# Attention phase: projection of the second head group and part of the second-half score maxima moved into the prologue, with the step plan of the first group rebalanced

A Trainium2 kernel in raw Bass, reviewed for correctness before it was run.

## The reference

~~~python
import numpy as np
import jax
import jax.numpy as jnp
def _softmax(x, axis=-1):
    return jax.nn.softmax(x, axis=axis)
def _gelu(x):
    return jax.nn.gelu(x, approximate=True)
def _silu(x):
    return jax.nn.silu(x)
def _sigmoid(x):
    return jax.nn.sigmoid(x)
def _layernorm(x, axis=-1, eps=1e-05):
    m = jnp.mean(x, axis=axis, keepdims=True)
    v = jnp.var(x, axis=axis, keepdims=True)
    return (x - m) / jnp.sqrt(v + eps)
def _scatter_add(tgt, idx, src, axis=0):
    return tgt.at[idx].add(src)
def _segment_sum(src, seg, n):
    return jax.ops.segment_sum(src, seg, n)
kernel_name = 'mk_cond_seq_d1_seqx_r4_e9ce3f'
def setup_inputs(seed: int=0):
    np.random.seed(seed)
    _w = jnp.asarray
    def _rec_inputs():
        import jax
        import jax.numpy as jnp
        _rk = jax.random.key(seed)
        x = 1.648e-05 + 1 * jax.random.normal(jax.random.fold_in(_rk, 1), (2, 1024, 288), jnp.float32)
        _lenS = 1024 - jax.random.randint(jax.random.fold_in(_rk, 7), (2,), 0, max(1, 1024 // 4) + 1, jnp.int32)
        _lenS2 = 1024 - jax.random.randint(jax.random.fold_in(_rk, 8), (2,), 0, max(1, 1024 // 4) + 1, jnp.int32)
        cond_1152 = 0.00914911 + 1.00357 * jax.random.normal(jax.random.fold_in(_rk, 11), (2, 288), jnp.float32)
        return (x, cond_1152)
    x, cond_1152 = _rec_inputs()
    def _L0_cond_setup():
        import jax, jax.numpy as jnp
        import numpy as np
        NUM_HEADS = 16
        NUM_EXPERTS = 4
        TOP_K = 2
        LN_EPS = 1e-06
        def _ln(h):
            mu = jnp.mean(h, axis=-1, keepdims=True)
            var = jnp.var(h, axis=-1, keepdims=True)
            return (h - mu) * jax.lax.rsqrt(var + LN_EPS)
        def _modulate(h, shift, scale):
            return h * (1.0 + scale[:, None, :]) + shift[:, None, :]
        key = jax.random.key(seed)
        ks = jax.random.split(key, 12)
        B, N, C = (8, 256, 288)
        H = 4 * C
        E = NUM_EXPERTS
        s = 0.02
        return {'x': jax.random.normal(ks[0], (B, N, C), jnp.float32), 'c': jax.random.normal(ks[1], (B, C), jnp.float32), 'w_adaln': jax.random.normal(ks[2], (C, 6 * C), jnp.float32) * s, 'b_adaln': jnp.zeros((6 * C,), jnp.float32), 'w_qkv': jax.random.normal(ks[3], (C, 3 * C), jnp.float32) * s, 'b_qkv': jnp.zeros((3 * C,), jnp.float32), 'w_proj': jax.random.normal(ks[4], (C, C), jnp.float32) * s, 'b_proj': jnp.zeros((C,), jnp.float32), 'w_gate': jax.random.normal(ks[5], (C, E), jnp.float32) * s, 'w1': jax.random.normal(ks[6], (E, C, H), jnp.float32) * s, 'b1': jnp.zeros((E, H), jnp.float32), 'w2': jax.random.normal(ks[7], (E, H, C), jnp.float32) * s, 'b2': jnp.zeros((E, C), jnp.float32)}
    _L0_cond_all = _L0_cond_setup()
    _L0_cond_in = {k: v for k, v in _L0_cond_all.items() if k in ('w_adaln', 'b_adaln', 'w_qkv', 'b_qkv', 'w_proj', 'b_proj', 'w_gate', 'w1', 'b1', 'w2', 'b2')}
    del _L0_cond_all
    return {'x': x, 'cond_1152': cond_1152, 'L0_cond_w_adaln': _L0_cond_in['w_adaln'], 'L0_cond_b_adaln': _L0_cond_in['b_adaln'], 'L0_cond_w_qkv': _L0_cond_in['w_qkv'], 'L0_cond_b_qkv': _L0_cond_in['b_qkv'], 'L0_cond_w_proj': _L0_cond_in['w_proj'], 'L0_cond_b_proj': _L0_cond_in['b_proj'], 'L0_cond_w_gate': _L0_cond_in['w_gate'], 'L0_cond_w1': _L0_cond_in['w1'], 'L0_cond_b1': _L0_cond_in['b1'], 'L0_cond_w2': _L0_cond_in['w2'], 'L0_cond_b2': _L0_cond_in['b2']}
def reference(x, cond_1152, L0_cond_w_adaln, L0_cond_b_adaln, L0_cond_w_qkv, L0_cond_b_qkv, L0_cond_w_proj, L0_cond_b_proj, L0_cond_w_gate, L0_cond_w1, L0_cond_b1, L0_cond_w2, L0_cond_b2):
    import jax
    import jax.numpy as jnp
    def _L0_cond_ref(x, c, w_adaln, b_adaln, w_qkv, b_qkv, w_proj, b_proj, w_gate, w1, b1, w2, b2):
        import jax, jax.numpy as jnp
        import numpy as np
        NUM_HEADS = 16
        NUM_EXPERTS = 4
        TOP_K = 2
        LN_EPS = 1e-06
        def _ln(h):
            mu = jnp.mean(h, axis=-1, keepdims=True)
            var = jnp.var(h, axis=-1, keepdims=True)
            return (h - mu) * jax.lax.rsqrt(var + LN_EPS)
        def _modulate(h, shift, scale):
            return h * (1.0 + scale[:, None, :]) + shift[:, None, :]
        B, N, C = x.shape
        nh = NUM_HEADS
        hd = C // nh
        mod = jax.nn.silu(c) @ w_adaln + b_adaln
        sh_msa, sc_msa, g_msa, sh_mlp, sc_mlp, g_mlp = jnp.split(mod, 6, axis=-1)
        h = _modulate(_ln(x), sh_msa, sc_msa)
        qkv = (h @ w_qkv + b_qkv).reshape(B, N, 3, nh, hd).transpose(2, 0, 3, 1, 4)
        q, k, v = (qkv[0], qkv[1], qkv[2])
        attn = jax.nn.softmax(jnp.einsum('bhqd,bhkd->bhqk', q, k) * hd ** (-0.5), axis=-1)
        o = jnp.einsum('bhqk,bhkd->bhqd', attn, v).transpose(0, 2, 1, 3).reshape(B, N, C)
        o = o @ w_proj + b_proj
        x = x + g_msa[:, None, :] * o
        xn = _modulate(_ln(x), sh_mlp, sc_mlp)
        xf = xn.reshape(-1, C)
        gate_logits = xf @ w_gate
        topk_logits, topk_idx = jax.lax.top_k(gate_logits, TOP_K)
        gates = jax.nn.softmax(topk_logits, axis=-1)
        cw = jnp.sum(jax.nn.one_hot(topk_idx, NUM_EXPERTS, dtype=xf.dtype) * gates[..., None], axis=1)
        hmid = jax.nn.gelu(jnp.einsum('tc,ech->eth', xf, w1) + b1[:, None, :], approximate=True)
        eo = jnp.einsum('eth,ehc->etc', hmid, w2) + b2[:, None, :]
        moe = jnp.einsum('te,etc->tc', cw, eo).reshape(B, N, C)
        return x + g_mlp[:, None, :] * moe
    x = _L0_cond_ref(x, cond_1152, L0_cond_w_adaln, L0_cond_b_adaln, L0_cond_w_qkv, L0_cond_b_qkv, L0_cond_w_proj, L0_cond_b_proj, L0_cond_w_gate, L0_cond_w1, L0_cond_b1, L0_cond_w2, L0_cond_b2)
    return x
_drawn_inputs = setup_inputs
def setup_inputs(seed=0):
    import zlib
    import numpy as np
    out = dict(_drawn_inputs(seed))
    spreads = {'L0_cond_b_adaln': (0.0, 0.428),
     'L0_cond_b_qkv': (0.0, 0.8),
     'L0_cond_b_proj': (0.0, 0.339),
     'L0_cond_b1': (0.0, 0.8),
     'L0_cond_b2': (0.0, 0.525)}
    factors = {'L0_cond_w_qkv': 8.0,
     'L0_cond_w_proj': 5.351,
     'L0_cond_w_gate': 2.874,
     'L0_cond_w1': 2.695}
    for name, (base, spread) in spreads.items():
        noise = np.random.default_rng([zlib.crc32(name.encode()), seed]).standard_normal(out[name].shape)
        drawn = base * np.exp(spread * noise) if base else spread * noise
        out[name] = jnp.asarray(drawn.astype(out[name].dtype))
    for name, factor in factors.items():
        out[name] = (out[name] * factor).astype(out[name].dtype)
    return out
~~~

## The kernel before

This version passed the check below.

Parts that the change does not touch are left out, as marked.

~~~python
from contextlib import ExitStack
import concourse.bass as bass
from concourse import mybir
ALU = mybir.AluOpType
ACT = mybir.ActivationFunctionType
AX = mybir.AxisListType
F32 = mybir.dt.float32
F32R = mybir.dt.float32r
P = 128
B, N, C = 2, 1024, 288
T = B * N
NT = T // P
NH, HD = 16, 18
HP = 32
HA = HD + 1
GH = 4
NG = NH // GH
GG = B * NG
GC = GH * HD
HALF = N // 2
KT = N // P
QT = HALF // P
MOD = 6 * C
NE, H = 4, 1152
HT = H // P
CH = 512
NCH = T // CH
TCH = CH // P
REM = C - 2 * P
LN_EPS = 1e-6
SCALE = HD ** -0.5
SH_MSA, SC_MSA = 0, C
G_MSA, SH_MLP, SC_MLP, G_MLP = 0, C, 2 * C, 3 * C
PRODUCTS = [(0, 0, 0, 0), (0, 1, 0, 1), (0, 2, 0, 2), (0, 0, 1, 0), (0, 1, 1, 1), (1, 0, 0, 0), (1, 1, 0, 1)]
def f32(ap):
    return ap.bitcast(F32)
def split_weights(eng, hi, lo, raw, done):
# ... lines 38 to 40 left out
    eng.tensor_tensor(lo, raw[:, 0:2], f32(hi[:, 0:2]), ALU.subtract).then_inc(done[0], 1)
    for i, q in enumerate((1, 3)):
        s = slice(q * HP, q * HP + REM)
        eng.wait_ge(done[0], n + 2 + i)
# ... lines 45 to 50 left out
LOADS = 5
# ... lines 52 to 58 left out
def build_kernel(nc, x, cond, w_adaln, b_adaln, w_qkv, b_qkv, w_proj, b_proj, w_gate, w1, b1, w2, b2, out):
    outer = ExitStack()
    def sb(stack, name, shape, dt=F32):
        return stack.enter_context(nc.sbuf_tensor(name, shape, dt))
    def pb(stack, name, shape, dt=F32):
        return stack.enter_context(nc.psum_tensor(name, shape, dt))
    def sem(stack, name):
        return stack.enter_context(nc.semaphore(name))
    o_dram = nc.dram_tensor("o_scratch", (GG, 2, P, QT * GC), F32, kind="Internal").ap()
# ... lines 68 to 98 left out
def split_group_weights(eng, wqk, g):
# ... lines 100 to 106 left out
    eng.tensor_tensor(lo, raw[:, 0:4], f32(hi[:, 0:4]), ALU.subtract).then_inc(w_split, 1)
    for i, q in enumerate((1, 3)):
        r = slice(q * HP, q * HP + REM)
        eng.wait_ge(w_split, 4 * g + 2 + i)
        eng.tensor_tensor(hi[r, 4:6], raw[r, 4:6], f32(hi[r, 4:6]), ALU.subtract).then_inc(w_split, 1)
    eng.wait_ge(w_split, 4 * g + 4)
def setup(nc, sb, pb, sem, xt, cond, w_adaln, b_adaln, w_qkv, b_qkv, x_hi, x_lo, mod_late, ident, half_neg, v_aug,
          wqk):
    ctx = ExitStack()
    KC, KN = 96, 3
    wqk_raw, wqk_hi, wqk_lo, bqk, w_ld, _, bias_ld = wqk
    with ctx:
# ... lines 119 to 168 left out
        MOD_BLOCKS = [(b, j) for b in range(B) for j in (1, 0)] + [(b, j) for b in range(B) for j in range(2, 6)]
        EARLY = 2 * C
        block = ctx.enter_context(nc.Block())
        @block.sync
        def _(sp):
            for b in range(B):
                sp.dma_start(cond_t[:, :, b], cond[b].rearrange("(k p) -> p k", p=KC)).then_inc(cond_ld, 16)
            for part, cols in enumerate((slice(0, EARLY), slice(EARLY, MOD))):
                sp.dma_start(wa[0:KC, :, cols], w_adaln[:, cols].rearrange("(k p) n -> p k n", p=KC))\
                  .then_inc(wa_ld[part], 16)
# ... lines 179 to 246 left out
            dve.wait_ge(silu_step, 2)
            nc.vector.tensor_tensor(silu[:], cond_t[:], sig[:], ALU.mult).then_inc(silu_step, 1)
            dve.wait_ge(silu_step, 3)
            for k in range(KN):
                nc.vector.tensor_copy(silu_b[0:KC, k], silu[:, k].unsqueeze(2).broadcast_to([KC, B, P]))\
                  .then_inc(silu_ok, 1)
            def moments(b):
                for t in range(b * KT, (b + 1) * KT):
                    dve.wait_ge(x_ld[t // 4], 16)
                    nc.vector.bn_stats(stats[:, t], x_in[:, t]).then_inc(stat_ok, 1)
                for t in range(b * KT, (b + 1) * KT):
                    dve.wait_ge(stat_ok, t + 1)
                    nc.vector.bn_aggr(mv[:, t], stats[:, t]).then_inc(mv_ok, 1)
                s = slice(b * KT, (b + 1) * KT)
                dve.wait_ge(mv_ok, (b + 1) * KT)
                nc.vector.tensor_scalar(veps[:, s], mv[:, s, 1], LN_EPS, None, ALU.add).then_inc(veps_ok, 1)
            def shifts(b):
                s = slice(b * KT, (b + 1) * KT)
                dve.wait_ge(rstd_ok, b + 1)
                nc.vector.tensor_tensor(shift[:, s], mv[:, s, 0], rstd[:, s], ALU.mult).then_inc(shift_ok, 1)
                dve.wait_ge(shift_ok, 2 * b + 1)
                nc.vector.tensor_scalar(shift[:, s], shift[:, s], -1.0, None, ALU.mult).then_inc(shift_ok, 1)
            def modulation(i):
                b, j = MOD_BLOCKS[i]
                dve.wait_ge(mod_mm, i + 1)
                dst = mod_early[:, b, j * C:(j + 1) * C] if j < 2 else mod_late[:, b, (j - 2) * C:(j - 1) * C]
                nc.vector.tensor_scalar(dst, mod_ps[i % 3][:, 0:C], 1.0 if j in (1, 4) else 0.0, None, ALU.add)\
                  .then_inc(mod_ok, 1)
            moments(0)
            shifts(0)
            for i in range(2 * B):
                modulation(i)
            moments(1)
            shifts(1)
            dve.wait_ge(mod_ok, 2 * B)
            dve.wait_ge(bv_ld, 16)
            def scale(t):
                dve.wait_ge(xn_ok, t + 1)
                if t >= 2:
                    dve.wait_ge(h_ok, t - 1)
                nc.vector.tensor_tensor(xm[:, t % 2], xn[:, t % 2], mod_early[:, t // KT, SC_MSA:SC_MSA + C],
                                        ALU.mult).then_inc(xm_ok, 1)
            def low_parts(t):
                s = slice(t * P, (t + 1) * P)
                dve.wait_ge(hi_ok, t + 1)
                nc.vector.tensor_tensor(x_lo[:, :, s], t_ps[t % 3][:, 0:2], f32(x_hi[:, 0:2, s]), ALU.subtract)
                nc.vector.tensor_tensor(x_hi[2 * HP:P, 2, s], t_ps[t % 3][2 * HP:P, 2], f32(x_hi[2 * HP:P, 2, s]),
                                        ALU.subtract).then_inc(lo_ok, 1)
            def values(t):
                dve.wait_ge(v_mm, t + 1)
                nc.vector.tensor_tensor(v_aug[:, t, :, 0:HD], v_ps[t % 2][:, 0:C].rearrange("p (h d) -> p h d", d=HD),
                                        bv[:].rearrange("p (h d) -> p h d", d=HD), ALU.add).then_inc(v_ok, 1)
            def late_modulation(r):
                if 2 * B + r < len(MOD_BLOCKS):
                    modulation(2 * B + r)
            rounds((8, values), (6, low_parts), (1, scale), extra=late_modulation)
        @block.tensor
        def _(pe):
            def modulation(i):
                b, j = MOD_BLOCKS[i]
                if i in (0, 2 * B):
                    pe.wait_ge(wa_ld[i // (2 * B)], 32)
                if i >= 3:
                    pe.wait_ge(mod_ok, i - 2)
                for k in range(KN):
                    rows = slice(0, KC + (k == KN - 1))
                    mm = nc.tensor.matmul(mod_ps[i % 3][:, 0:C], silu_b[rows, k, b], wa[rows, k, j * C:(j + 1) * C],
                                          start=(k == 0), stop=(k == KN - 1))
                mm.then_inc(mod_mm, 1)
            pe.wait_ge(silu_ok, KN + 1)
            for i in range(2 * B):
                modulation(i)
            pe.wait_ge(const_ok, 3)
            pe.wait_ge(wv_ok, 4)
            def transposes(t):
                pe.wait_ge(rem_ok, t + 1)
                if t >= 3:
                    pe.wait_ge(lo_ok, t - 2)
                for k in range(3):
                    mm = nc.tensor.transpose(t_ps[t % 3][:, k], h[:, t % 4, k * P:(k + 1) * P], ident[:])
                mm.then_inc(t_ok, 1)
            def values(t):
                pe.wait_ge(lo_ok, t + 1)
                if t >= 2:
                    pe.wait_ge(v_ok, t - 1)
                for i, (xs, xk, ws, wk) in enumerate(PRODUCTS):
                    mm = nc.tensor.matmul(v_ps[t % 2][:, 0:C], (x_hi, x_lo)[xs][:, xk, t * P:(t + 1) * P],
                                          (wv_hi, wv_lo)[ws][:, wk], start=(i == 0), stop=(i == 6))
                mm.then_inc(v_mm, 1)
            def late_modulation(r):
                if 2 * B + r < len(MOD_BLOCKS):
                    modulation(2 * B + r)
            rounds((7, values), (4, transposes), extra=late_modulation)
STEPS = 2 * KT
MAXIMA = GH * QT
LATE = 4
def plan(g):
    tiles, proj, rows, outs = ([[] for _ in range(STEPS)] for _ in range(4))
    def spread(group, first_tile, first_step, counts):
        for st, n in enumerate(counts, first_step):
            tiles[st] += [(group, first_tile + i) for i in range(n)]
            first_tile += n
    if g == 0:
        spread(0, MAXIMA, 0, (3, 3, 3, 3, 2, 2))
        spread(1, 0, 7, (3, 3, 4, 4, 4, 3, 3, 2, 2))
        rows[5], rows[11], outs[12] = [(0, 1)], [(1, 0)], [(0, 0)]
        for u, st in enumerate((0, 1, 2, 3)):
            proj[st] = [(1, u)]
        for u, st in enumerate((9, 10, 13, 14)):
            proj[st] = [(2, u)]
    else:
        outs[1], outs[11], rows[2] = [(g - 1, 1)], [(g, 0)], [(g, 1)]
        spread(g, 2 * MAXIMA - LATE, 0, (2, 2))
        if g + 1 < GG:
            spread(g + 1, 0, 2, (2, 2, 2, 2, 2, 2, 2, 2, 2, 2, 2, 2, 2, 2))
            rows[10] = [(g + 1, 0)]
        if g + 2 < GG:
            for u, st in enumerate((4, 6, 8, 13)):
                proj[st] = [(g + 2, u)]
    return tiles, proj, rows, outs
def attention(nc, sb, pb, sem, w_qkv, x_hi, x_lo, ident, v_aug, wqk, o_dram):
    ctx = ExitStack()
    with ctx:
        wqk_raw, wqk_hi, wqk_lo, bqk, w_ld, w_split, bias_ld = wqk
        proj_f = sb(ctx, "proj_f", [P, 2, HALF])
        parts = sb(ctx, "parts", [P, 4, 2, HALF], F32R)
        Q_LO, Q_HI, K_HI, K_LO = range(4)
        rows_dram = nc.dram_tensor("rows_scratch", (GG, 2, 2, GH * QT, P), F32, kind="Internal").ap()
        stack = [sb(ctx, f"stack{i}", [3 * HP, GH, 2, 2, HALF], F32R) for i in range(2)]
        negmax = sb(ctx, "negmax", [P, 2, 2, GH * QT])
        rows_hi = sb(ctx, "rows_hi", [GH * QT, 2, P], F32R)
        rows_lo = sb(ctx, "rows_lo", [GH * QT, 2, P], F32R)
        probs = sb(ctx, "probs", [P, 2, GH, HALF])
        o_sb = sb(ctx, "o_sb", [P, 2, HALF])
        rsum = sb(ctx, "rsum", [P, 2, QT * GH])
        o_norm = sb(ctx, "o_norm", [P, 2, QT * GH, HD])
        s_ps = [pb(ctx, f"s_ps{i}", [P, HALF]) for i in range(2)]
        m_ps = [pb(ctx, f"m_ps{i}", [P, N]) for i in range(2)]
        o_ps = pb(ctx, "o_ps", [P, HALF])
        misc = pb(ctx, "misc", [P, HALF])
        zero_ok = sem(ctx, "zero_ok")
        proj_mm = sem(ctx, "proj_mm")
        proj_ok = sem(ctx, "proj_ok")
        parts_ok = sem(ctx, "parts_ok")
        stack_ld = [sem(ctx, f"stack_ld{h}") for h in range(GH)]
        max_mm = sem(ctx, "max_mm")
        max_free = sem(ctx, "max_free")
        rows_mm = sem(ctx, "rows_mm")
        rows_step = sem(ctx, "rows_step")
        rows_ld = [sem(ctx, f"rows_ld{i}") for i in range(2)]
        rows_st = [sem(ctx, f"rows_st{i}") for i in range(2)]
        score_mm = sem(ctx, "score_mm")
        exp_free = sem(ctx, "exp_free")
        pv_free = sem(ctx, "pv_free")
        o_evac = sem(ctx, "o_evac")
        out_mm = sem(ctx, "out_mm")
        rsum_ok = sem(ctx, "rsum_ok")
        out_ok = sem(ctx, "out_ok")
        out_st = [sem(ctx, f"out_st{i}") for i in range(2)]
        block = ctx.enter_context(nc.Block())
        def low_part(eng, g, u):
            n = 4 * g + u
            half, a = u // 2, u % 2
            eng.wait_ge(proj_ok, n + 1)
            eng.tensor_tensor(parts[:, (Q_LO, K_LO)[a], half], proj_f[:, u % 2], f32(parts[:, (Q_HI, K_HI)[a], half]),
                              ALU.subtract).then_inc(parts_ok, 1)
        def max_tile(m):
            return m // MAXIMA, (m // QT) % GH, m % QT
        @block.sync
        def _(sp):
            def load_w(g):
                if g < GG:
                    sp.wait_ge(w_split, 4 * g)
                    load_group_weights(sp, w_qkv, wqk_raw, w_ld, g)
            def load_stack(g):
                s = g % 2
                sp.wait_ge(parts_ok, 4 * (g + 1))
                if g >= 2:
                    sp.wait_ge(score_mm, 64 * (g - 1))
                n = HP if g < 2 else HA
                for h in range(GH):
                    for q, kinds in enumerate((slice(Q_HI, K_HI + 1), slice(Q_HI, K_LO + 1, 2), slice(Q_LO, K_HI + 1, 2))):
                        sp.dma_start(f32(stack[s][q * HP:q * HP + n, h]).rearrange("p a b n -> p a (b n)"),
                                     f32(parts[h * HP:h * HP + n, kinds]).rearrange("p a b n -> p a (b n)"))\
                          .then_inc(stack_ld[h], 16)
            def load_rows_of_max(g, half):
                n, s = 2 * g + half, g % 2
                sp.wait_ge(rows_step, 2 * (n + 1))
                for part, rows in enumerate((rows_hi, rows_lo)):
                    sp.dma_start(rows_dram[g, half, part], f32(rows[:, half])).then_inc(rows_st[half], 16)
                sp.wait_ge(rows_st[half], 32 * (g + 1))
                for part, q in enumerate((0, 2)):
                    sp.dma_start(f32(stack[s][q * HP + HD:q * HP + HA, :, 0, half]),
                                 rows_dram[g, half, part].rearrange("(a h t) n -> a h (t n)", a=1, h=GH))\
                      .then_inc(rows_ld[half], 16)
            def store(g, half):
                n = 2 * g + half
                sp.wait_ge(out_ok, n + 1)
                sp.dma_start(o_dram[g, half], o_norm[:, half].rearrange("p t d -> p (t d)")).then_inc(out_st[half], 16)
            load_w(1)
            load_stack(0)
            load_rows_of_max(0, 0)
            for g in range(GG):
                if g + 1 < GG:
                    load_stack(g + 1)
                if g == 0:
                    load_rows_of_max(0, 1)
                    load_w(2)
                else:
                    load_rows_of_max(g, 1)
                    store(g - 1, 1)
                if g + 1 < GG:
                    load_rows_of_max(g + 1, 0)
                store(g, 0)
                load_w(g + 3)
            store(GG - 1, 1)
            for half in range(2):
                sp.wait_ge(out_st[half], 16 * GG)
        @block.gpsimd
        def _(pool):
            def split_w(g):
                if g < GG:
                    pool.wait_ge(proj_mm, 4 * g)
                    split_group_weights(pool, wqk, g)
            split_w(1)
            for g in range(GG):
                for st in range(STEPS):
                    for unit in plan(g)[1][st]:
                        low_part(pool, *unit)
                        if unit[1] == 3:
                            split_w(unit[0] + 1)
        @block.scalar
        def _(act):
            act.sem_inc(exp_free, 2)
            act.wait_ge(bias_ld, 16 * 16)
            def project_high(g, u):
                half, a = u // 2, u % 2
                act.wait_ge(proj_mm, 4 * g + u + 1)
                if u == 0:
                    for h in range(GH):
                        act.wait_ge(stack_ld[h], 48 * g)
                nc.scalar.activation(parts[:, (Q_HI, K_HI)[a], half], misc[:], ACT.Identity, bias=bqk[:, g, a:a + 1])
            def project(g, u):
                n, a = 4 * g + u, u % 2
                if n >= 2:
                    act.wait_ge(parts_ok, n - 1)
                nc.scalar.activation(proj_f[:, u % 2], misc[:], ACT.Identity, bias=bqk[:, g, a:a + 1])\
                  .then_inc(proj_ok, 1)
            def out_of_bank(g, half):
                n = 2 * g + half
                act.wait_ge(pv_free, 2 + 16 * g + KT * (half + 1))
                if n >= 2:
                    act.wait_ge(out_mm, n - 1)
                nc.scalar.copy(o_sb[:, half], o_ps[:]).then_inc(o_evac, 1)
            for u in range(4):
                project_high(0, u)
                project(0, u)
            for g in range(GG):
                for st in range(STEPS):
                    units = plan(g)[1][st - 1] if st >= 1 else []
                    for unit in units:
                        project_high(*unit)
                    for h in range(GH):
                        n = 64 * g + 4 * st + h
                        if h == 1:
                            for unit in units:
                                project(*unit)
                        if h == 2:
                            if st == 0 and g >= 1:
                                out_of_bank(g - 1, 1)
                            if st == KT:
                                out_of_bank(g, 0)
                        act.wait_ge(score_mm, n + 1)
                        if h == 0:
                            act.wait_ge(pv_free, 16 * g + st + 1)
                        nc.scalar.activation(probs[:, st % 2, h], s_ps[h % 2][:], ACT.Exp, scale=SCALE)\
                          .then_inc(exp_free, 1)
            out_of_bank(GG - 1, 1)
        @block.vector
        def _(dve):
            nc.vector.memset(o_ps[:], 0.0).then_inc(zero_ok, 1)
            dve.sem_inc(max_free, 2)
            def maximum(g, m):
                half = m // 16
                n = 32 * g + m
                dve.wait_ge(max_mm, n + 1)
                nc.vector.tensor_reduce(negmax[:, half, g % 2, m % 16:m % 16 + 1],
                                        m_ps[m % 2][:], AX.X, ALU.max, negate=True).then_inc(max_free, 1)
            def rows(g, half):
                n = 2 * g + half
                dve.wait_ge(rows_mm, n + 1)
                if g >= 1:
                    dve.wait_ge(rows_ld[half], 32 * g)
                nc.vector.tensor_copy(rows_hi[:, half], misc[0:GH * QT, 0:P]).then_inc(rows_step, 1)
                dve.wait_ge(rows_step, 2 * n + 1)
                nc.vector.tensor_tensor(rows_lo[:, half], misc[0:GH * QT, 0:P], f32(rows_hi[:, half]),
                                        ALU.subtract).then_inc(rows_step, 1)
            def normalise(g, half):
                n = 2 * g + half
                o = misc[:].rearrange("p (t c) -> p t c", c=HP)
                dve.wait_ge(out_mm, n + 1)
                nc.vector.reciprocal(rsum[:, half], o[:, :, HD]).then_inc(rsum_ok, 1)
                dve.wait_ge(rsum_ok, n + 1)
                if g >= 1:
                    dve.wait_ge(out_st[half], 16 * g)
                nc.vector.tensor_tensor(o_norm[:, half], o[:, :, 0:HD],
                                        rsum[:, half].unsqueeze(2).broadcast_to([P, QT * GH, HD]),
                                        ALU.mult).then_inc(out_ok, 1)
            for u in range(4):
                low_part(dve, 0, u)
            for m in range(MAXIMA):
                maximum(0, m)
            rows(0, 0)
            for g in range(GG):
                for tiles, _, row_turns, out_turns in zip(*plan(g)):
                    for tile in tiles:
                        maximum(*tile)
                    for turn in row_turns:
                        rows(*turn)
                    for turn in out_turns:
                        normalise(*turn)
            normalise(GG - 1, 1)
        @block.tensor
        def _(pe):
            pe.sem_inc(pv_free, 2)
            last_use = [None]
            def take_misc(next_use):
                if last_use[0] is not None:
                    s, v = last_use[0]
                    pe.wait_ge(s, v)
                last_use[0] = next_use
            def project(g, u):
                half, a = u // 2, u % 2
                take_misc((proj_ok, 4 * g + u + 1))
                if u == 0:
                    pe.wait_ge(w_split, 4 * (g + 1))
                tok = (g // NG) * N + half * HALF
                for i, (xs, xk, ws, wk) in enumerate(PRODUCTS):
                    w = (wqk_hi, wqk_lo)[ws][:, wk, a].rearrange("p h d -> p (h d)")
                    mm = nc.tensor.matmul(misc[:], w, (x_hi, x_lo)[xs][:, xk, tok:tok + HALF],
                                          start=(i == 0), stop=(i == 6))
                mm.then_inc(proj_mm, 1)
            def maximum(g, m):
                half, h, qt = max_tile(m)
                n, s = 32 * g + m, g % 2
                if half == 0 and qt == 0:
                    pe.wait_ge(stack_ld[h], 48 * (g + 1))
                pe.wait_ge(max_free, n + 1)
                for kh in range(2):
                    mm = nc.tensor.matmul(m_ps[m % 2][:, kh * HALF:(kh + 1) * HALF],
                                          stack[s][:, h, 0, half, qt * P:(qt + 1) * P], stack[s][:, h, 1, kh],
                                          start=True, stop=True)
                mm.then_inc(max_mm, 1)
            def rows(g, half):
                n = 2 * g + half
                take_misc((rows_step, 2 * (n + 1)))
                pe.wait_ge(max_free, 2 + 32 * g + 16 * (half + 1))
                nc.tensor.transpose(misc[0:GH * QT, 0:P], negmax[:, half, g % 2], ident[:]).then_inc(rows_mm, 1)
            def outputs(g, half):
                n = 2 * g + half
                take_misc((out_ok, n + 1))
                pe.wait_ge(o_evac, n + 1)
                for t in range(QT):
                    mm = nc.tensor.transpose(misc[:, t * P:(t + 1) * P], o_sb[:, half, t * P:(t + 1) * P], ident[:])
                mm.then_inc(out_mm, 1)
            def scores(g, st, heads):
                half, kt, s = st // KT, st % KT, g % 2
                if kt == 0:
                    pe.wait_ge(rows_ld[half], 32 * (g + 1))
                for h in heads:
                    n = 64 * g + 4 * st + h
                    pe.wait_ge(exp_free, n + 1)
                    nc.tensor.matmul(s_ps[h % 2][:], stack[s][:, h, 1, kt // QT, (kt % QT) * P:(kt % QT + 1) * P],
                                     stack[s][:, h, 0, half], start=True, stop=True).then_inc(score_mm, 1)
            def values(g, st):
                half, kt = st // KT, st % KT
                pe.wait_ge(exp_free, 2 + 64 * g + 4 * (st + 1))
                if kt == 0:
                    n = 2 * g + half
                    if isinstance(n, int) and n == 0:
                        pe.wait_ge(zero_ok, 1)
                    else:
                        pe.wait_ge(o_evac, n)
                tile = (g // NG) * KT + kt
                for h in range(GH):
                    mm = nc.tensor.matmul(o_ps[h * HP:h * HP + HA], v_aug[:, tile, (g % NG) * GH + h],
                                          probs[:, st % 2, h], start=(kt == 0), stop=(kt == KT - 1))
                mm.then_inc(pv_free, 1)
            for u in range(4):
                project(0, u)
            for m in range(MAXIMA):
                maximum(0, m)
            rows(0, 0)
            for g in range(GG):
                for st, (tiles, units, row_turns, out_turns) in enumerate(zip(*plan(g))):
                    scores(g, st, (0,))
                    for tile in tiles[:1]:
                        maximum(*tile)
                    scores(g, st, (1,))
                    if st >= 1:
                        values(g, st - 1)
                    elif g >= 1:
                        values(g - 1, STEPS - 1)
                    scores(g, st, (2,))
                    for tile in tiles[1:2]:
                        maximum(*tile)
                    scores(g, st, (3,))
                    for tile in tiles[2:]:
                        maximum(*tile)
                    for turn in row_turns:
                        rows(*turn)
                    for turn in out_turns:
                        outputs(*turn)
                    for unit in units:
                        project(*unit)
            values(GG - 1, STEPS - 1)
            outputs(GG - 1, 1)
def experts(nc, sb, pb, sem, xt, ot, o_dram, w_proj, b_proj, w_gate, w1, b1, w2, b2, x_hi, x_lo, mod_late, ident,
            half_neg):
    ctx = ExitStack()
    PIECE = 3 * P
    PIECES = 6
    x1_dram = nc.dram_tensor("x1_scratch", (P, NT, C), F32, kind="Internal").ap()
    with ctx:
        w1_hi = [sb(ctx, "w1_hi0", [P, 3, H], F32R)]
        w1_lo = [sb(ctx, "w1_lo0", [P, 2, H], F32R)]
        w2_hi = [sb(ctx, "w2_hi0", [P, HT, C], F32R)]
        w2_lo = [sb(ctx, "w2_lo0", [P, HT, C], F32R)]
        w_raw = sb(ctx, "w_raw", [P, 2, 3, PIECE])
        b1c = sb(ctx, "b1c", [P, NE, HT])
        b2b = sb(ctx, "b2b", [P, NE, C])
        cw = sb(ctx, "cw", [P, NT, NE])
        piece_ld = [sem(ctx, f"piece_ld{i}") for i in range(2)]
        piece_hi = sem(ctx, "piece_hi")
        piece_step = sem(ctx, "piece_step")
        piece_ok = sem(ctx, "piece_ok")
        b1_ld = sem(ctx, "b1_ld")
        b2_ld = sem(ctx, "b2_ld")
        def load_piece(eng, e, i):
            n = PIECES * e + i
            buf = w_raw[:, i % 2]
            if n >= 2:
                eng.wait_ge(piece_ok, n - 1)
            if i < 3:
                c = slice(i * PIECE, (i + 1) * PIECE)
                eng.dma_start(buf[:, 0:2], w1[e, 0:2 * P, c].rearrange("(k p) n -> p k n", p=P))\
                   .then_inc(piece_ld[i % 2], 16)
                for q in range(4):
                    eng.dma_start(buf[q * HP:q * HP + REM, 2], w1[e, 2 * P:C, c]).then_inc(piece_ld[i % 2], 16)
            else:
                r = slice((i - 3) * PIECE, (i - 2) * PIECE)
                eng.dma_start(buf[:, :, 0:C], w2[e, r].rearrange("(k p) n -> p k n", p=P))\
                   .then_inc(piece_ld[i % 2], 16)
        def piece(e, i):
            if i < 3:
                c = slice(i * PIECE, (i + 1) * PIECE)
                return w_raw[:, i % 2], w1_hi[e % 2][:, :, c], w1_lo[e % 2][:, :, c]
            r = slice(3 * (i - 3), 3 * (i - 2))
            return w_raw[:, i % 2, :, 0:C], w2_hi[e % 2][:, r], w2_lo[e % 2][:, r]
        def high_piece(copy, eng, e, i):
            loads = (LOADS, 2 * LOADS, 2 * LOADS + 1) if i % 2 == 0 else (LOADS, LOADS + 1, LOADS + 2)
            eng.wait_ge(piece_ld[i % 2], 16 * (loads[2] * e + loads[i // 2]))
            raw, hi, _ = piece(e, i)
            copy(hi, raw).then_inc(piece_hi, 1)
        def low_piece(pool, e, i):
            pool.wait_ge(piece_hi, PIECES * e + i + 1)
            raw, hi, lo = piece(e, i)
            if i >= 3:
                nc.gpsimd.tensor_tensor(lo, raw, f32(hi), ALU.subtract).then_inc(piece_ok, 1)
                return
            steps = 6 * e + 2 * i
            nc.gpsimd.tensor_tensor(lo, raw[:, 0:2], f32(hi[:, 0:2]), ALU.subtract).then_inc(piece_step, 1)
            pool.wait_ge(piece_step, steps + 1)
            nc.gpsimd.tensor_tensor(hi[HP:2 * HP, 2], raw[HP:2 * HP, 2], f32(hi[HP:2 * HP, 2]), ALU.subtract)\
              .then_inc(piece_step, 1)
            pool.wait_ge(piece_step, steps + 2)
            nc.gpsimd.tensor_tensor(hi[3 * HP:P, 2], raw[3 * HP:P, 2], f32(hi[3 * HP:P, 2]), ALU.subtract)\
              .then_inc(piece_ok, 1)
            pool.wait_ge(piece_ok, PIECES * e + i + 1)
        between(nc, sb, pb, sem, xt, o_dram, w_proj, b_proj, w_gate, b1, b2, x_hi, x_lo, mod_late, ident, half_neg,
                x1_dram, b1c, b2b, cw, b1_ld, b2_ld, load_piece, high_piece, low_piece, PIECES)
        w1_hi.append(sb(ctx, "w1_hi1", [P, 3, H], F32R))
        w1_lo.append(sb(ctx, "w1_lo1", [P, 2, H], F32R))
        w2_hi.append(sb(ctx, "w2_hi1", [P, HT, C], F32R))
        w2_lo.append(sb(ctx, "w2_lo1", [P, HT, C], F32R))
        mixture(nc, sb, pb, sem, ot, x_hi, x_lo, mod_late, x1_dram, w1_hi, w1_lo, w2_hi, w2_lo, b1c, b2b, cw,
                b1_ld, b2_ld, piece_ok, load_piece, high_piece, low_piece, PIECES)
def between(nc, sb, pb, sem, xt, o_dram, w_proj, b_proj, w_gate, b1, b2, x_hi, x_lo, mod_late, ident, half_neg,
            x1_dram, b1c, b2b, cw, b1_ld, b2_ld, load_piece, high_piece, low_piece, PIECES):
    ctx = ExitStack()
    with ctx:
# ... lines 738 to 877 left out
        def _(dve):
# ... lines 879 to 932 left out
            pairs = [(i, j) for i in range(NE) for j in range(i + 1, NE)]
            for n, (i, j) in enumerate(pairs):
                then(nc.vector.tensor_tensor(ge[:, n], logits[:, :, i], logits[:, :, j], ALU.is_ge))
                then(nc.vector.tensor_tensor(rank[:, :, j], rank[:, :, j], ge[:, n], ALU.add))
# ... lines 937 to 947 left out
        def _(pe):
            def attn_transposes(t):
# ... lines 950 to 954 left out
                mm.then_inc(to_mm, 1)
            def project(t):
                pe.wait_ge(olo_ok, t + 1)
                if t == 0:
                    pe.wait_ge(wp_ok, 4)
                if t >= 2:
                    pe.wait_ge(gy_ok, t - 1)
                for i, (xs, xk, ws, wk) in enumerate(PRODUCTS):
                    mm = nc.tensor.matmul(y_ps[t % 2][:, 0:C], (ot_hi, ot_lo)[xs][:, t % 3, xk], (wp_hi, wp_lo)[ws][:, wk],
                                          start=(i == 0), stop=(i == 6))
# ... lines 965 to 972 left out
            def gate(t):
                pe.wait_ge(lo_ok, t + 1)
                if t == 0:
                    pe.wait_ge(wg_ok, 4)
                for i, (xs, xk, ws, wk) in enumerate(PRODUCTS):
                    mm = nc.tensor.matmul(gate_ps[:, t], (x_hi, x_lo)[xs][:, xk, t * P:(t + 1) * P],
                                          (wg_hi, wg_lo)[ws][:, wk], start=(i == 0), stop=(i == 6))
                mm.then_inc(gate_mm, 1)
            rounds((16, gate), (13, x_transposes), (4, project), (1, attn_transposes))
def mixture(nc, sb, pb, sem, ot, x_hi, x_lo, mod_late, x1_dram, w1_hi, w1_lo, w2_hi, w2_lo, b1c, b2b, cw,
            b1_ld, b2_ld, piece_ok, load_piece, high_piece, low_piece, PIECES):
    ctx = ExitStack()
    RING = 3
    LAG = 2
    assert HT % RING == 0
    with ctx:
# ... lines 989 to 1110 left out
        def _(pe):
            pe.sem_inc(down_mm, RING)
            for e in range(NE):
                pe.wait_ge(piece_ok, PIECES * (e + 1))
                def chunk(c, n, e=e):
                    w1s, w2s = (w1_hi[e % 2], w1_lo[e % 2]), (w2_hi[e % 2], w2_lo[e % 2])
                    def up(ht):
                        k = n * HT + ht
                        pe.wait_ge(gelu_ok, k + 1)
                        for i, (xs, xk, ws, wk) in enumerate(PRODUCTS):
                            mm = nc.tensor.matmul(h_ps[ht % RING][:], w1s[ws][:, wk, ht * P:(ht + 1) * P],
                                                  (x_hi, x_lo)[xs][:, xk, bass.ds(c * CH, CH)],
                                                  start=(i == 0), stop=(i == 6))
                        mm.then_inc(up_mm, 1)
                    def down(ht):
                        k = n * HT + ht
                        pe.wait_ge(split_ok, RING + k + 1)
                        for t in range(TCH):
                            if ht == 0:
                                pe.wait_ge(part_ok, n * TCH + t + 1)
                            s = slice(t * P, (t + 1) * P)
                            for i, (hs, ws) in enumerate(((hid_hi, 0), (hid_hi, 1), (hid_lo, 0))):
                                mm = nc.tensor.matmul(y_ps[t][:, 0:C], hs[:, ht % RING, s], w2s[ws][:, ht],
                                                      start=(ht == 0 and i == 0), stop=(ht == HT - 1 and i == 2))
# ... lines 1135 to 1142 left out
_INS = ["x", "cond_1152", "L0_cond_w_adaln", "L0_cond_b_adaln", "L0_cond_w_qkv", "L0_cond_b_qkv", "L0_cond_w_proj",
        "L0_cond_b_proj", "L0_cond_w_gate", "L0_cond_w1", "L0_cond_b1", "L0_cond_w2", "L0_cond_b2"]
def kernel(**inputs):
# ... lines 1146 to 1150 left out
    for name in _INS:
        a = np.ascontiguousarray(inputs[name])
        arrays[f"in_{name}"] = a
        args.append(nc.dram_tensor(f"in_{name}", a.shape, mybir.dt.from_np(a.dtype), kind="ExternalInput").ap())
    out = nc.dram_tensor("out", (B, N, C), F32, kind="ExternalOutput").ap()
# ... lines 1156 to 1159 left out
~~~

## The change

The change shortens the first attention group by moving work out of its sixteen steps. Group 1's four Q/K projections are interleaved with the first sixteen maxima, and eight more maxima (`AHEAD = 24`) run before the step loop. With that work gone, group 0's plan spreads the remaining maxima more evenly and brings forward the row transposes, the first output and the projections of group 2. The engine prologues on TensorE, ScalarE, VectorE and GpSimd are extended to match.

~~~diff
--- before.py
+++ after.py
@@ -339,21 +339,20 @@
             rounds((7, values), (4, transposes), extra=late_modulation)
 STEPS = 2 * KT
 MAXIMA = GH * QT
 LATE = 4
+AHEAD = 24
 def plan(g):
     tiles, proj, rows, outs = ([[] for _ in range(STEPS)] for _ in range(4))
     def spread(group, first_tile, first_step, counts):
         for st, n in enumerate(counts, first_step):
             tiles[st] += [(group, first_tile + i) for i in range(n)]
             first_tile += n
     if g == 0:
-        spread(0, MAXIMA, 0, (3, 3, 3, 3, 2, 2))
-        spread(1, 0, 7, (3, 3, 4, 4, 4, 3, 3, 2, 2))
-        rows[5], rows[11], outs[12] = [(0, 1)], [(1, 0)], [(0, 0)]
-        for u, st in enumerate((0, 1, 2, 3)):
-            proj[st] = [(1, u)]
-        for u, st in enumerate((9, 10, 13, 14)):
+        spread(0, AHEAD, 0, (2, 2, 2, 2))
+        spread(1, 0, 5, (3, 3, 3, 3, 3, 3, 2, 2, 2, 2, 2))
+        rows[4], rows[10], outs[11] = [(0, 1)], [(1, 0)], [(0, 0)]
+        for u, st in enumerate((1, 3, 6, 8)):
             proj[st] = [(2, u)]
     else:
         outs[1], outs[11], rows[2] = [(g - 1, 1)], [(g, 0)], [(g, 1)]
         spread(g, 2 * MAXIMA - LATE, 0, (2, 2))
@@ -468,8 +467,11 @@
                 if g < GG:
                     pool.wait_ge(proj_mm, 4 * g)
                     split_group_weights(pool, wqk, g)
             split_w(1)
+            for u in range(4):
+                low_part(pool, 1, u)
+            split_w(2)
             for g in range(GG):
                 for st in range(STEPS):
                     for unit in plan(g)[1][st]:
                         low_part(pool, *unit)
@@ -497,11 +499,11 @@
                 act.wait_ge(pv_free, 2 + 16 * g + KT * (half + 1))
                 if n >= 2:
                     act.wait_ge(out_mm, n - 1)
                 nc.scalar.copy(o_sb[:, half], o_ps[:]).then_inc(o_evac, 1)
-            for u in range(4):
-                project_high(0, u)
-                project(0, u)
+            for g, u in [(g, u) for g in range(2) for u in range(4)]:
+                project_high(g, u)
+                project(g, u)
             for g in range(GG):
                 for st in range(STEPS):
                     units = plan(g)[1][st - 1] if st >= 1 else []
                     for unit in units:
@@ -556,8 +558,10 @@
                 low_part(dve, 0, u)
             for m in range(MAXIMA):
                 maximum(0, m)
             rows(0, 0)
+            for m in range(MAXIMA, AHEAD):
+                maximum(0, m)
             for g in range(GG):
                 for tiles, _, row_turns, out_turns in zip(*plan(g)):
                     for tile in tiles:
                         maximum(*tile)
@@ -635,9 +639,13 @@
             for u in range(4):
                 project(0, u)
             for m in range(MAXIMA):
                 maximum(0, m)
+                if m % 4 == 3:
+                    project(1, m // 4)
             rows(0, 0)
+            for m in range(MAXIMA, AHEAD):
+                maximum(0, m)
             for g in range(GG):
                 for st, (tiles, units, row_turns, out_turns) in enumerate(zip(*plan(g))):
                     scores(g, st, (0,))
                     for tile in tiles[:1]:
~~~

## The check

The check is the build for the chip, then a run in the instruction-level simulator with its race detector on. The run must end, and the outputs must be finite and agree with the reference within bounds. The ways it can end:

A. it passes
B. a data race: two accesses to the same memory (SBUF, PSUM or DRAM) that nothing orders, a PSUM bank conflict among them
C. a semaphore race: a wait that different increments can meet, or an increment or clear that is not ordered with a wait and can change what the wait sees
D. deadlock or hang: instructions wait on each other for ever, whether the build finds the cycle, the simulator stops, or the run times out
E. NaN or inf turns up in an output or on the way
F. wrong values: finite, but they differ from the reference by more than the check allows
G. a read of memory that was never written or still holds another tile's data, or an access out of bounds
H. the build refuses the kernel: no space, an operand or instruction that the hardware rules do not allow, or a check of the builder such as low-precision accumulation
I. the chip stops the program with an error

## The review, before the run

**Plan contents.** Group 0 now has tiles 24..31 in steps 0-3. Group 1's tiles 0..27 run in steps 5-15 (6×3 + 5×2 = 28). The remaining four still come from `spread(g, 2 * MAXIMA - LATE, 0, (2, 2))`. Row turn (0,1) at step 4 follows tile 31. Row turn (1,0) at step 10 follows 18 tiles and needs 16. Counts are safe.

**Prologue maxima.** PE and DVE both run tiles 0..15, `rows(0, 0)`, then 16..23. `max_free` starts at 2 and gains one per reduce, so the two `m_ps` buffers alternate as before. Tiles 16..23 read half 1 of `stack[0]`. `load_rows_of_max(0, 0)` writes half 0 only. Safe.

**`misc` bank.** The PE chain is proj_ok 1..8, then rows_step 2, proj_ok 9 and 10, rows_step 4, proj_ok 11 and 12, rows_step 6, out_ok 1. Each `take_misc` waits on the last reader of the previous use. Safe.

**`parts` and `proj_f` for group 1.**
- `project_high(1, 0)` waits `stack_ld[h] >= 48`, so group 0's stack copies have read `parts`. Those copies need only `parts_ok >= 4`, from DVE's four `low_part` calls.
- ACT's `project(1, 2)` needs `parts_ok >= 5`. GpSimd supplies it with `low_part(pool, 1, 0)` after `proj_ok >= 5`. No cycle.
- `load_stack(1)` needs `parts_ok >= 8`, which the prologue reaches.

**Group 1 weights.** PE's `project(1, 0)` waits `w_split >= 8`. SP issues `load_w(1)` first, and `split_w(1)` waits `proj_mm >= 4`. This is satisfiable.

**Group 2 weights: the least trusted place.** The plan now puts `proj[st] = [(2, u)]` at steps 1, 3, 6 and 8. Previously they were at 9, 10, 13 and 14. In PE's `project(2, 0)`, `if u == 0: pe.wait_ge(w_split, 4 * (g + 1))` means `w_split >= 12`.

Only GpSimd's `split_w(2)` takes the count from 8 to 12. It moved into the prologue, but it still needs group 2's raw weights in `wqk_raw`. That buffer is refilled group by group: `load_w` waits `w_split >= 4 * g` before overwriting it.

SP's program was not changed. Its order is `load_w(1)`, `load_stack(0)`, `load_rows_of_max(0, 0)`, `load_stack(1)`, `load_rows_of_max(0, 1)`, `load_w(2)`. With g = 0 and half = 1, `load_rows_of_max` has n = 1 and executes `sp.wait_ge(rows_step, 2 * (n + 1))`, so `rows_step >= 4`.

At that moment `rows_step` is 2, from `rows(0, 0)`. The next two increments come from DVE's `rows(0, 1)`, which waits `rows_mm >= 2`. PE produces that in `rows(0, 1)`, planned at step 4 by `rows[4]`.

The wait chain is:
- PE, group 0 step 1, stopped in `project(2, 0)` on `w_split >= 12` (value 8).
- GpSimd, stopped in `split_w(2)` on the load of group 2.
- SP, stopped in `load_rows_of_max(0, 1)` on `rows_step >= 4`, with `load_w(2)` behind it.
- DVE's `rows(0, 1)`, which needs the PE transpose from step 4, after step 1 in PE's in-order stream.

This is a closed cycle. ACT joins it at step 2, where `project_high(2, 0)` waits `proj_mm >= 9` (value 8). In the old plan rows (0,1) sat at step 5 and project (2,0) at step 9, so SP always passed to `load_w(2)` in time.

The left-out lines of `split_group_weights` could open the cycle only by not waiting for the load. The version before would then have raced on `wqk_raw`, and it passed.

**Later groups.** For g ≥ 1 the plan is unchanged: rows (g,1) at step 2 precede projections at step 4. `load_w(3)` follows `store(0, 0)`, whose output moved to step 11 of group 0. Project (3,0) is in group 1. No second cycle was found.

**Numerics, shapes and space.** Operands, dtypes and allocations are untouched. The work is only reordered, and no unordered access was found before the stall.

Chances: A 3%, B 2%, C 1%, D 92%, E 0.5%, F 0.5%, G 0.5%, H 0.3%, I 0.2%.

Forecast: D.

## The result

The version deadlocked.

~~~text
DeadlockException: Deadlock detected!
simulate(): machine quiescent with 58 timeline(s) still parked — deadlock:
  core 0 I-1127: parked on SemWait { wait: SyncWait { sync_type: semaphore, id: 100, ant_name: Some("w_ld"), wait_mode: sem_ge_imm, wait_value: Some(288), wait_reg: None }, receive_overhead_ns: 35 }
  core 0 I-1129: parked on DeviceAcquire { device: Engine { engine: Pool, component: WAIT_STAGE }, role: OTHER, parts: DeviceParts { mask: 65535, mode: 0 } }
  core 0 I-1131: parked on DeviceAcquire { device: Engine { engine: Pool, component: WAIT_STAGE }, role: OTHER, parts: DeviceParts { mask: 65535, mode: 0 } }
  core 0 I-1133: parked on DeviceAcquire { device: Engine { engine: Pool, component: WAIT_STAGE }, role: OTHER, parts: DeviceParts { mask: 65535, mode: 0 } }
  core 0 I-1135: parked on DeviceAcquire { device: Engine { engine: Pool, component: WAIT_STAGE }, role: OTHER, parts: DeviceParts { mask: 65535, mode: 0 } }
  core 0 I-1296: parked on SemWait { wait: SyncWait { sync_type: semaphore, id: 136, ant_name: Some("proj_mm"), wait_mode: sem_ge_imm, wait_value: Some(9), wait_reg: None }, receive_overhead_ns: 4 }
  core 0 I-2666: parked on SemWait { wait: SyncWait { sync_type: semaphore, id: 143, ant_name: Some("max_mm"), wait_mode: sem_ge_imm, wait_value: Some(29), wait_reg: None }, receive_overhead_ns: 7 }
  core 0 I-2668: parked on DeviceAcquire { device: Engine { engine: DVE, component: WAIT_STAGE }, role: OTHER, parts: DeviceParts { mask: 65535, mode: 0 } }
  core 0 I-2670: parked on DeviceAcquire { device: Engine { engine: DVE, component: WAIT_STAGE }, role: OTHER, parts: DeviceParts { mask: 65535, mode: 0 } }
  core 0 I-2672: parked on DeviceAcquire { device: Engine { engine: DVE, component: WAIT_STAGE }, role: OTHER, parts: DeviceParts { mask: 65535, mode: 0 } }
  core 0 I-2674: parked on DeviceAcquire { device: Engine { engine: DVE, component: WAIT_STAGE }, role: OTHER, parts: DeviceParts { mask: 65535, mode: 0 } }
  core 0 I-2676: parked on DeviceAcquire { device: Engine { engine: DVE, component: WAIT_STAGE }, role: OTHER, parts: DeviceParts { mask: 65535, mode: 0 } }
  core 0 I-2678: parked on DeviceAcquire { device: Engine { engine: DVE, component: WAIT_STAGE }, role: OTHER, parts: DeviceParts { mask: 65535, mode: 0 } }
  core 0 I-2680: parked on DeviceAcquire { device: Engine { engine: DVE, component: WAIT_STAGE }, role: OTHER, parts: DeviceParts { mask: 65535, mode: 0 } }
  core 0 I-2682: parked on DeviceAcquire { device: Engine { engine: DVE, component: WAIT_STAGE }, role: OTHER, parts: DeviceParts { mask: 65535, mode: 0 } }
[cut]
~~~

## The repair

A later version passed the same check. Against the failing version:

~~~diff
--- before.py
+++ after.py
@@ -438,25 +438,25 @@
                     sp.dma_start(f32(stack[s][q * HP + HD:q * HP + HA, :, 0, half]),
                                  rows_dram[g, half, part].rearrange("(a h t) n -> a h (t n)", a=1, h=GH))\
                       .then_inc(rows_ld[half], 16)
             def store(g, half):
                 n = 2 * g + half
                 sp.wait_ge(out_ok, n + 1)
                 sp.dma_start(o_dram[g, half], o_norm[:, half].rearrange("p t d -> p (t d)")).then_inc(out_st[half], 16)
             load_w(1)
             load_stack(0)
+            load_w(2)
             load_rows_of_max(0, 0)
             for g in range(GG):
                 if g + 1 < GG:
                     load_stack(g + 1)
                 if g == 0:
                     load_rows_of_max(0, 1)
-                    load_w(2)
                 else:
                     load_rows_of_max(g, 1)
                     store(g - 1, 1)
                 if g + 1 < GG:
                     load_rows_of_max(g + 1, 0)
                 store(g, 0)
                 load_w(g + 3)
             store(GG - 1, 1)
             for half in range(2):
~~~

## Which parts matter

Each of these was run through the same check:

- only the part of the repair at lines 447 to 447 (from `load_rows_of_max(0, 0)`) of the failing version: failed with a data race ("RaceCondition: Single-core race (core 0) / WRITE(wqk_raw) without proper synchronization with prior op READ(wqk_raw) which is Pool instruction #55, but this WRITE is only synchronized with Pool instructions through #52. The current op is SDMA packets on HWDGE queue of SP (qSPDynamicHW) engines 0,1,2,3,4,5,6,7,8,9,10,11,12,13,14,15 (#87 on engine 0). / Prior Instruction I-1152 :  PL TensorCopy wait:S[w_ld]>=384 out=[dt.float32r@wqk_hi_set:[[768, 128], [32, 24], [1, 18]]] in=[dt.float32@wqk_raw_set:[[432, 128], [1, 432]]]  update:S[w_split]++1")
- only the part of the repair at lines 453 to 453 (from `load_w(2)`) of the failing version: deadlocked, as before

## Why

**The fault.** The new plan runs a projection before the row turn that its weight load depends on, while SP's program keeps its old order. Three places make it together.
- `for u, st in enumerate((1, 3, 6, 8))` puts `project(2, 0)` at step 1 of group 0.
- `rows[4], rows[10], outs[11] = [(0, 1)], [(1, 0)], [(0, 0)]` puts `rows(0, 1)` at step 4.
- SP still issues `load_w(2)` after `load_rows_of_max(0, 1)`.

**Each engine in code order.**
- **PE.** `project(2, 0)` is the last work of step 1, and `rows(0, 1)` stands later, in step 4. `project(2, 0)` waits `w_split` >= 12. Groups 0 and 1 have brought it to 8.
- **GpSimd.** `split_w(2)` closes its prologue. It would bring `w_split` to 12, but it first waits for the load of group 2.
- **SP.** `load_rows_of_max(0, 1)` stands before `load_w(2)`. It waits `rows_step` >= 4, and `rows(0, 0)` has given 2.
- **DVE.** The next two `rows_step` increments are in its `rows(0, 1)`, which needs PE's transpose of step 4.

So PE waits for GpSimd, GpSimd for SP, SP for DVE, and DVE for an instruction behind PE's own wait.

**The message fits.**
- The Pool wait is `w_ld` >= 288. With the 384 in the partial repair's message (group 3), this fits 96 per group, so 288 is the third load, that of group 2.
- ACT waits `proj_mm` >= 9. That is `project_high(2, 0)`: 4 * 2 + 0 + 1.
- DVE waits `max_mm` >= 29, so PE has finished 28 tiles. There were 24 in the prologue, and steps 0 and 1 add two each. PE therefore got through the tiles of step 1 and stopped before those of step 2.

The waits of SP and PE are not in the printed part of the message; they follow from the code.

The version before had `rows(0, 1)` at step 5 and `project(2, 0)` at step 9, so SP reached `load_w(2)` in time.

**The repair.** `load_w(2)` moves ahead of `load_rows_of_max(0, 0)`. There it waits only `w_split` >= 8. `split_w(1)` meets that count from `load_w(1)` and `proj_mm` >= 4, and no row turn is involved. The edge from GpSimd to the row turn is gone, so the cycle is cured and not hidden.

Both lines are needed.
- The deletion alone leaves no load of group 2 at all, and that run deadlocked as before.
- The addition alone gets past the deadlock but loads group 2 twice. The second load raises `w_ld` to 384, the value on which the split of group 3 waits. That split can then start before group 3's load, whose own guard is only `w_split` >= 12.

The reported race is that read of `wqk_raw` against a later DMA write. Its "through #52" fits `load_w(3)` after `store(0, 0)`. The `out_ok` chain passes ACT's wait on `parts_ok` >= 10, which is `low_part(2, 1)`. Two more low parts then precede the split's `TensorCopy`, #55. The identification rests on this count. That split could also take group 2's weights for group 3; no run shows values.

**Not settled.** Moving `load_w(2)` only as far as just before `load_rows_of_max(0, 1)`, or moving `project(2, 0)` behind the row turn, should also open the cycle by reading (not run).

## On a chip

The same harm would be expected on a chip: the cycle is in the program's own semaphore waits and in-order streams, so the engines would wait until the run times out. This rests on the code and on the Trainium skill's "Debugging Trainium Hangs", which names an unsatisfiable set of semaphore waits as a cause of kernel hangs; no chip run is shown.

## The review in hindsight

The review was right. The deciding step was to follow `w_split >= 12` past GpSimd, its only producer, to the load that feeds it, and then to write out SP's unchanged order: "SP, stopped in `load_rows_of_max(0, 1)` on `rows_step >= 4`, with `load_w(2)` behind it." Setting step 1 against step 4 in PE's stream closed the cycle.

It handled the left-out lines of `split_group_weights` properly, arguing that a split without a wait for the load would already have raced in the version that passed. The Pool wait on `w_ld` >= 288 confirms that wait. The prediction for ACT, `proj_mm >= 9`, appears in the message unchanged.

One detail is sharper in the message than in the review. DVE had not yet reached `rows(0, 1)`; it stood at tile 28, in step 2. That follows from PE stopping at the end of step 1 and does not alter the cycle.

## What to carry to other kernels

When work is moved earlier on some engines, write out the unchanged in-order stream of every engine that feeds it, the DMA issuer above all, and look for a wait ahead of the feeding instruction that needs something later in the consumer's stream. Here the projection moved before a row turn on which the load of its own weights was queued.

When a load is moved to an earlier place, remove the old issue. A duplicate raises the cumulative semaphore and can satisfy the next group's wait, which in the partial repair ended in a data race.
